# A change to a kernel

A Trainium2 kernel in raw Bass. Each change is traced through the code before it is run; then its result is given, and at the end why.

## The inputs

The reference program's inputs, by name, type and shape:

~~~text
L0_attn_a_x: float32 [2, 1024, 128]
L0_attn_a_ln1_w: float32 [128]
L0_attn_a_ln2_w: float32 [128]
L0_attn_a_w_in: float32 [256, 128]
L0_attn_a_w_gate: float32 [256, 128]
L0_attn_a_a_param: float32 [256]
L0_attn_a_w_a: float32 [256, 256]
L0_attn_a_w_out: float32 [128, 256]
L0_attn_a_w_mlp_gate: float32 [512, 128]
L0_attn_a_w_mlp_up: float32 [512, 128]
L0_attn_a_w_mlp_down: float32 [128, 512]
L0_attn_b_Wq: float32 [128, 128]
L0_attn_b_Wk: float32 [128, 128]
L0_attn_b_Wv: float32 [128, 128]
L0_attn_b_rel_bias_table: float32 [511, 16]
L0_attn_b_ln_gamma: float32 [128]
L0_attn_b_ln_beta: float32 [128]
L0_ffn_wi: float32 [512, 128]
L0_ffn_bi: float32 [512]
L0_ffn_wo: float32 [128, 512]
L0_ffn_bo: float32 [128]
L0_ffn_lora_A: float32 [8, 16, 128]
L0_ffn_lora_B: float32 [8, 512, 16]
L0_ffn_gate_w: float32 [8, 128]
L0_ffn_gate_b: float32 [8]
~~~

## The kernel

This version passes the check below. Parts that the changes do not touch are left out, as marked.

~~~python
import numpy as np
import concourse.bass as bass
from concourse import mybir
from contextlib import ExitStack
FP32 = mybir.dt.float32
BF16 = mybir.dt.bfloat16
ALU = mybir.AluOpType
ACT = mybir.ActivationFunctionType
AXX = mybir.AxisListType.X
P = 128
NB = 2
S = 1024
NT = S // P
HALF = S // 2
TH = NT // 2
BLOCKS = [(b, h) for b in range(NB) for h in range(2)]
REC = 2
FC = 4
NE, RANK = 8, 16
UW = P + NE
NH, HD = 16, 8
GH = 4
GW = GH * HD
NG = NH // GH
GROUPS = NB * NG
BUFS = 3
NPART = 3
STACK = NPART * NPART * HD
DEPTH = STACK + NPART
VW = 32
BIASW = 512
LAST = 510
LN_EPS, RMS_EPS = 1e-5, 1e-6
SCALE = float(P) ** -0.5
UNDERFLOW = -87.336544
N_CONSTS = 5 + NE
ONE_PAIR = float(np.array([0x3F803F80], np.uint32).view(np.float32)[0])
N_REC, N_MLP, N_FFN0, N_ATTN, N_OUT, N_FFN1 = range(6)
# ... lines 39 to 61 stand in the diff
        jobs += [(f"Trec.{b}.{h}", "act") for h in range(2)]
        for kind in ("XI", "G", "A"):
            for x, y in ((0, 0), (0, 1), (1, 0), (1, 1)):
                h, c = (y, x) if kind == "A" else (x, y)
                jobs.append((f"{kind}.{b}.{h}.{c}", "act"))
# ... lines 67 to 71 left out
    for q in range(len(BLOCKS) + 2):
        if q < 4:
            b, h = BLOCKS[q]
            for c in range(FC):
                jobs += [(f"MG.{b}.{h}.{c}", "dve"), (f"MU.{b}.{h}.{c}", "dve")]
        if 1 <= q < 5:
# ... lines 78 to 107 stand in the diff
MAXES = GH * NT
FIRST = 2
EARLY = 10
NEXT_MAXES = [("max", 1, k) for k in range(EARLY, MAXES)]
AFTER_NEXT = [("max", 2, 0), ("turn", 1, 0)] + [("max", 2, k) for k in range(1, EARLY)]
# ... lines 113 to 118 stand in the diff
LOGITS_STEP, ROUTE_STEP = 11, 13
def ring_of(left):
    return (RING_LAST, RING_BEFORE_LAST, RING)[min(left, 2)]
def ring_needs(items, k):
    kind, d, _ = items[k]
    made_from = {"turn": ("max", d, MAXES - 1), "bias_turn": ("bias", d, 0)}.get(kind)
    return max(k - 1, items.index(made_from) + 1 if made_from in items else 0)
def build(nc, x_in, out, w, tab):
    ctx = ExitStack()
    with ctx:
        def sb(name, shape, dt=FP32):
            return ctx.enter_context(nc.sbuf_tensor(name, shape, dt))
        def sem(name):
            return ctx.enter_context(nc.semaphore(name))
# ... lines 133 to 144 left out
        woT = sb("woT", [P, FC, P])
# ... lines 146 to 150 left out
        wqkvT = sb("wqkvT", [P, 3, P])
# ... lines 152 to 155 left out
        ones = sb("ones", [P, P])
        rank_of = sb("rank_of", [P, NE])
        one_pair = sb("one_pair", [P, 1])
        neghalf = sb("neghalf", [P, 2 * TH])
# ... lines 160 to 166 left out
        v_all = x1[:].rearrange("p b t c -> p (b t c)").rearrange("p (g t c) -> p g t c", g=GROUPS, t=NT)
# ... lines 168 to 170 left out
        veps = sb("veps", [P, NB, 2, 2 * TH])
        rstd = sb("rstd", [P, NB, 2, 2 * TH])
        msq = sb("msq", [P, NB, NT])
        hT = sb("hT", [P, NB, S])
        oT = sb("oT", [P, NB, S])
        DENSE = 11 * S
        TAIL = 8 * S
        arena = sb("arena", [P, NB * DENSE + TAIL])
        def carve(start, *shapes):
            tiles_ = []
            for shape in shapes:
                size = 1
                for n in shape:
                    size *= n
                flat = arena[:, start:start + size]
                axes = " ".join(f"a{i}" for i in range(len(shape)))
                tiles_.append(flat.rearrange(f"p ({axes}) -> p {axes}", **{f"a{i}": n for i, n in enumerate(shape)}) if len(shape) > 1 else flat)
                start += size
            return tiles_
        rec, mlp, moe = [], [], []
        for b in range(NB):
# ... lines 192 to 203 stand in the diff
                                                     ("lg", "ls", "ls2", "ex", "key", "pick0", "pick1", "pickd"))
        m1, m2, k1, k2, esum, ersum, e2, val = (sb(n, [P, NB, NT]) for n in ("m1", "m2", "k1", "k2", "esum", "ersum", "e2", "val"))
        cs = sb("cs", [P, NB, P])
        negmax = sb("negmax", [P, BUFS, GH * NT])
        nm_rest = sb("nm_rest", [GH * NT, P])
        nm_part = sb("nm_part", [GH * NT, NPART, P], BF16)
# ... lines 210 to 213 left out
        banks = ctx.enter_context(nc.psum_tensor("banks", [P, 8, HALF], FP32))
        def slot_of(n):
            return banks[:, 2 * (n % 2):2 * (n % 2) + 2, :]
        def score_bank(g, n):
            return banks[:, 4 + (g * STEPS * GH + n) % 3, :]
        pv_bank = banks[:, 7, :]
        w_small = sem("w_small")
        w_rec, w_mlp, w_ffn, w_att, bo2_ready, k_ones = (sem(n) for n in ("w_rec", "w_mlp", "w_ffn", "w_att", "bo2_ready", "k_ones"))
# ... lines 222 to 224 left out
        filled, act_emptied, dve_emptied = sem("filled"), sem("act_emptied"), sem("dve_emptied")
        stats_ready, rstd_ready, norm_ready = sem("stats_ready"), sem("rstd_ready"), sem("norm_ready")
        one_minus_sq, root_ready, y_ready, gate_sig = sem("one_minus_sq"), sem("root_ready"), sem("y_ready"), sem("gate_sig")
        logits_ready, exps_ready, second_ready, exp2_ready = (sem(n) for n in ("logits_ready", "exps_ready", "second_ready", "exp2_ready"))
        h_ready = sem("h_ready")
        qk_high, qk_mid, qk_low = sem("qk_high"), sem("qk_mid"), sem("qk_low")
        qk_stored = [sem(f"qk_stored{b}") for b in range(NB)]
        products_loaded = [[sem(f"products_loaded{n}{h}") for h in range(GH)] for n in range(BUFS)]
        bias_loaded, varying_ready, v_ready = sem("bias_loaded"), sem("varying_ready"), sem("v_ready")
        ring_filled, ring_emptied, negmax_split = sem("ring_filled"), sem("ring_emptied"), sem("negmax_split")
        negmax_loaded = sem("negmax_loaded")
        scores_filled, exp_done, pv_done, pv_out = sem("scores_filled"), sem("exp_done"), sem("pv_done"), sem("pv_out")
# ... lines 237 to 246 left out
        def emptied(name):
            engine, k = EMPTYING[name]
            return (act_emptied if engine == "act" else dve_emptied), k
# ... lines 250 to 255 left out
        def _(sp):
# ... lines 257 to 265 left out
            for dst, src in ((wqkvT[:], rows_of(w["wqkvT"])), (gamma[:], w["gamma"].broadcast_to([P, P])),
                             (beta[:], w["beta"].broadcast_to([P, P])), (t_last[:], w["t_last"].broadcast_to([P, GROUPS * GH]))):
                sp.dma_start(dst, src).then_inc(w_att, 16)
            def store_parts(b):
                for k in range(4):
# ... lines 271 to 277 stand in the diff
                    head = bass.ds(G * GW + h * HD, HD)
                    for i in range(NPART):
                        rows = slice(i * NPART * HD, (i + 1) * NPART * HD)
                        sp.dma_start(qs[rows, buf, h, :], scratch[0, i, head, :].unsqueeze(0).broadcast_to([NPART, HD, S])).then_inc(products_loaded[buf][h], 16)
# ... lines 282 to 287 left out
            def load_bias(G):
                sp.dma_start(bias_raw, bass.AP(tensor=tab.tensor, offset=G * (GH * tab.shape[1]),
                                               ap=[[1, P], [tab.shape[1], GH], [1, BIASW]])).then_inc(bias_loaded, 16)
            def round_(G, n, left):
                if left >= 2:
                    sp.wait_ge(scores_filled, at(G, scores_filled, FIRST * GH))
# ... lines 294 to 312 left out
            for b, h in BLOCKS:
                sp.wait_ge(*emptied(f"R1.{b}.{h}"))
                sp.dma_start(x_tiles(out, b)[:, h * TH:(h + 1) * TH, :], x[:, b, h * TH:(h + 1) * TH, :]).then_inc(stored, 16)
            sp.wait_ge(stored, len(BLOCKS) * 16)
        @block.gpsimd
        def _(pool):
            pool.dma_start(x0[:, 1], x_tiles(x_in, 1)).then_inc(x_loaded[1], 16)
            pool.memset(ident[:], 0.0).then_inc(zeroed, 1)
            pool.memset(neghalf[:], -0.5).then_inc(consts, 1)
            pool.memset(ones[:], 1.0).then_inc(consts, 1)
# ... lines 323 to 328 left out
                               pattern=[[-1, P]], channel_multiplier=1).then_inc(consts, 1)
            pool.wait_ge(consts, N_CONSTS)
# ... lines 331 to 337 stand in the diff
                pool.wait_ge(rstd_ready, 2 * NORM_AT[N_REC, b] + 2)
                for t in range(NT):
                    last = pool.tensor_scalar(z[:, b, t, :], x0[:, b, t, :], mv[:, b, t, 0:1], rstd[:, b, t // TH, t % TH:t % TH + 1],
                                              ALU.subtract, ALU.mult)
                last.then_inc(z_ready, 1)
            for n in (N_MLP, N_FFN0, N_ATTN):
                for b in range(NB):
                    rstds(n, b)
            def v_copy(G, buf):
                pool.tensor_copy(vpg[:, buf, :, :, 0:HD], v_all[:, bass.ds(G, 1), :, :].rearrange("p o t (h d) -> p (o t) h d", d=HD)).then_inc(v_ready, 1)
            pool.wait_ge(*emptied("R0.1.1"))
            pool.memset(vpg, 0.0).then_inc(zeroed, 1)
            pool.wait_ge(zeroed, 2)
            pool.memset(vpg[:, :, :, :, HD:HD + 1], 1.0).then_inc(v_ones, 1)
# ... lines 352 to 355 left out
            pool.wait_ge(w_att, 16 * 4)
            pool.wait_ge(*emptied("V.1.1"))
# ... lines 358 to 363 left out
            def round_(G, n, left):
# ... lines 365 to 370 left out
                pool.drain()
# ... lines 372 to 379 left out
        def _(act):
            for dst, src in ((ln1_w[:], w["ln1_w"]), (a_param[:], w["a_param"]), (ln2_w[:], w["ln2_w"]), (bi[:], w["bi"]), (bo[:], w["bo"])):
                act.dma_start(dst, src).then_inc(w_small, 16)
            def take(name, dst, func=ACT.Identity, signal=None, **kw):
                act.wait_ge(filled, INDEX[name] + 1)
                act.activation(dst, banks[:, BANK[name], :], func, **kw).then_inc(signal or act_emptied, 1)
            def half(tile, h):
                return tile[:, h * HALF:(h + 1) * HALF]
            def ffn(f):
# ... lines 389 to 398 stand in the diff
                for h in range(2):
                    take(f"T{f}.{b}.{h}", half(hT[:, b], h))
            def route(f, b):
                act.wait_ge(logits_ready, NB * f + b + 1)
                act.activation(ex[:, b], ls[:, b], ACT.Exp).then_inc(exps_ready, 1)
                act.wait_ge(second_ready, NB * f + b + 1)
                act.activation(e2[:, b], m2[:, b], ACT.Exp).then_inc(exp2_ready, 1)
            def expand(f, q):
                b, h = BLOCKS[q]
                h0, _, _, _, umT = moe[b]
                for k in range(2):
                    take(f"X{f}.{b}.{h}.{k}", half(umT[:, k, :], h))
                for c in range(FC):
# ... lines 412 to 417 stand in the diff
            for b in range(NB):
                xinT, gT, aT, sT, _ = rec[b]
                for h in range(2):
                    take(f"Trec.{b}.{h}", half(hT[:, b], h), scale=ln1_w[:])
# ... lines 422 to 437 left out
            for q in range(len(BLOCKS) + 1):
                if q < 4:
                    b, h = BLOCKS[q]
                    sg = mlp[b][0]
                    for c in range(FC):
                        k = h * FC + c
                        if k >= 2:
                            act.wait_ge(*emptied(f"MG.{b}.{(k - 2) // FC}.{(k - 2) % FC}"))
                        take(f"MG.{b}.{h}.{c}", sg[:, k % 2, :], ACT.Sigmoid, signal=gate_sig)
                if q >= 1:
                    b, h = BLOCKS[q - 1]
                    take(f"MD.{b}.{h}", half(oT[:, b], h))
            act.wait_ge(bo2_ready, 1)
# ... lines 451 to 469 stand in the diff
            def step(G, g, s):
                if s >= 2 or not (isinstance(G, int) and G == 0):
                    act.wait_ge(pv_done, at(G, pv_done, s - 1))
# ... lines 473 to 479 stand in the diff
                        act.wait_ge(ring_filled, at(G, ring_filled, 0))
                        take_pv(G, 0)
# ... lines 482 to 500 left out
        def _(dve):
            def bank(name, width=HALF):
# ... lines 503 to 511 left out
            def stats_half(n, b, src, h):
                for t in range(h * TH, (h + 1) * TH):
                    dve.bn_stats(stats[:, b, t, :], tile_of(src, b, t))
                dve.drain()
                for t in range(h * TH, (h + 1) * TH):
                    dve.bn_aggr(mv[:, b, t, :], stats[:, b, t, :])
                dve.drain()
                mean, var = mv[:, b, tiles(h), 0], mv[:, b, tiles(h), 1]
                if n == N_MLP:
                    dve.tensor_tensor(msq[:, b, tiles(h)], mean, mean, ALU.mult)
                    dve.drain()
                    dve.scalar_tensor_tensor(out=veps[:, b, h, 0:TH], in0=var, scalar=RMS_EPS, in1=msq[:, b, tiles(h)],
                                             op0=ALU.add, op1=ALU.add).then_inc(stats_ready, 1)
                elif n == N_REC:
                    dve.tensor_scalar(veps[:, b, h, TH:2 * TH], var, 1.0 + RMS_EPS, RMS_EPS * LN_EPS, ALU.mult, ALU.add)
                    dve.drain()
                    dve.tensor_scalar(veps[:, b, h, 0:TH], var, LN_EPS, None, ALU.add).then_inc(stats_ready, 1)
                else:
                    dve.tensor_scalar(veps[:, b, h, 0:TH], var, LN_EPS, None, ALU.add).then_inc(stats_ready, 1)
            def normed_half(n, b, src, h):
                dve.wait_ge(rstd_ready, 2 * NORM_AT[n, b] + h + 1)
                for t in range(h * TH, (h + 1) * TH):
                    r = rstd[:, b, h, TH + t % TH:TH + t % TH + 1] if n == N_REC else rstd[:, b, h, t % TH:t % TH + 1]
                    dst = tile_of(nt, b, t) if src is not o_tok else nt[:, b, t, :].rearrange("p (g c) -> p g c", g=NG)
                    if n == N_MLP:
                        last = dve.tensor_scalar(dst, tile_of(src, b, t), r, None, ALU.mult)
                    else:
                        last = dve.tensor_scalar(dst, tile_of(src, b, t), mv[:, b, t, 0:1], r, ALU.subtract, ALU.mult)
                if n != N_OUT:
                    last.then_inc(norm_ready, 1)
            def norm(n, b, src):
                dve.drain()
                for h in range(2):
                    stats_half(n, b, src, h)
                for h in range(2):
                    normed_half(n, b, src, h)
# ... lines 548 to 559 left out
            def route(f, b):
# ... lines 561 to 580 left out
                um = moe[b][3]
                for j in range(NT // 2):
                    u = bank(f"U{f}.{b}.{j}", 2 * UW).rearrange("p (t c) -> p t c", c=UW)[:, :, 0:P].rearrange("p t (e r) -> p t e r", r=RANK)
                    for k, pick in enumerate((pick0, pickd)):
                        last = dve.tensor_tensor(um[:, k, 2 * j:2 * j + 2, :].rearrange("p t (e r) -> p t e r", r=RANK), u,
# ... lines 586 to 589 left out
                dve.drain()
                dve.reciprocal(ersum[:, b], esum[:, b])
                dve.drain()
                dve.wait_ge(exp2_ready, NB * f + b + 1)
                dve.scalar_tensor_tensor(out=val[:, b], in0=e2[:, b], scalar=1.0, in1=ersum[:, b], op0=ALU.add, op1=ALU.mult)
            def sums(f, q):
                b, h = BLOCKS[q]
                h0, h1, hs, _, _ = moe[b]
                for c in range(FC):
                    name = f"HB{f}.{b}.{h}.{c}"
                    wait_filled(name)
                    dve.tensor_scalar(h1[:, c % 2, :], bank(name), bi[:, c:c + 1], 0.0, ALU.add, ALU.max).then_inc(dve_emptied, 1)
                    dve.wait_ge(*emptied(name))
                    dve.tensor_tensor(hs[:, c, h * HALF:(h + 1) * HALF], h1[:, c % 2, :], h0[:, c, :], ALU.add).then_inc(h_ready, 1)
            def add_ffn(f, q):
                b, h = BLOCKS[q]
                name = f"R{f}.{b}.{h}"
                wait_filled(name)
                for t in range(h * TH, (h + 1) * TH):
# ... lines 609 to 624 stand in the diff
                norm(N_REC, b, x0)
            dve.wait_ge(w_small, 16 * 5)
            dve.tensor_scalar(bo2[:], bo[:], 2.0, None, ALU.mult).then_inc(bo2_ready, 1)
            for b in range(NB):
                xinT, gT, aT, sT, yT = rec[b]
                for c in range(REC):
                    dve.wait_ge(*emptied(f"A.{b}.1.{c}"))
                    dve.tensor_tensor(sT[:, c, :], aT[:, c, :], aT[:, c, :], ALU.mult)
                    dve.drain()
                    dve.tensor_scalar(sT[:, c, :], sT[:, c, :], -1.0, 1.0, ALU.mult, ALU.add).then_inc(one_minus_sq, 1)
                for c in range(REC):
                    dve.wait_ge(root_ready, REC * b + c + 1)
                    dve.tensor_tensor(sT[:, c, :], sT[:, c, :], xinT[:, c, :], ALU.mult)
                    dve.drain()
                    dve.tensor_tensor_scan(yT[:, c, :], aT[:, c, :], sT[:, c, :], 0.0, ALU.mult, ALU.add)
                    dve.drain()
# ... lines 641 to 651 left out
            dve.drain()
            dve.wait_ge(w_ffn, 16 * 5)
            for q in range(len(BLOCKS) + 2):
                if q < 4:
                    b, h = BLOCKS[q]
                    sg, sgu, m_T = mlp[b]
                    for c in range(FC):
                        k = h * FC + c
                        dve.wait_ge(gate_sig, q * FC + c + 1)
                        dve.tensor_tensor(sgu[:, k % 2, :], sg[:, k % 2, :], bank(f"MG.{b}.{h}.{c}"), ALU.mult).then_inc(dve_emptied, 1)
                        wait_filled(f"MU.{b}.{h}.{c}")
                        dve.wait_ge(*emptied(f"MG.{b}.{h}.{c}"))
                        dve.tensor_tensor(m_T[:, c, h * HALF:(h + 1) * HALF], sgu[:, k % 2, :], bank(f"MU.{b}.{h}.{c}"), ALU.mult).then_inc(dve_emptied, 1)
                if q >= 2:
                    b, h = BLOCKS[q - 2]
                    wait_filled(f"Rmlp.{b}.{h}")
                    dve.tensor_tensor(x[:, b, tiles(h), :], x[:, b, tiles(h), :], bank(f"Rmlp.{b}.{h}").rearrange("p (t d) -> p t d", d=P), ALU.add).then_inc(dve_emptied, 1)
# ... lines 669 to 699 stand in the diff
                rows = slot[0:GH * NT, 0, 0:P]
                dve.tensor_copy(nm_part[:, 0, :], rows)
                dve.drain()
                dve.tensor_tensor(nm_rest[:], rows, nm_part[:, 0, :], ALU.subtract).then_inc(ring_emptied, 1)
                dve.drain()
                dve.tensor_copy(nm_part[:, 1, :], nm_rest[:])
                dve.drain()
                dve.tensor_tensor(nm_part[:, 2, :], nm_rest[:], nm_part[:, 1, :], ALU.subtract).then_inc(negmax_split, 1)
            def empty(G, g, item, slot):
                kind, d, k = item
                if kind == "max":
                    max_item(slot, (g + d) % BUFS, k).then_inc(ring_emptied, 1)
                elif kind == "turn":
                    split_negmax(slot)
                elif kind == "bias":
                    dve.tensor_copy(biasT, slot[:, 0, :]).then_inc(ring_emptied, 1)
                elif kind == "bias_turn":
                    dve.tensor_copy(bias_tok[:], slot[:, 0, :].rearrange("p (t g v) -> p t g v", g=GH, v=VW)[:, :, :, 0:HD]).then_inc(ring_emptied, 1)
                else:
                    o = slot.rearrange("p a (t g v) -> p (a t) g v", g=GH, v=VW)
                    dst = o_tok[:, bass.ds(G, 1), :, :].rearrange("p o t (g d) -> p (o t) g d", d=HD)
                    dve.reciprocal(rl[:], o[:, :, :, HD])
                    dve.drain()
                    dve.tensor_tensor(dst, o[:, :, :, 0:HD], rl[:].unsqueeze(3).broadcast_to([P, NT, GH, HD]), ALU.mult).then_inc(ring_emptied, 1)
# ... lines 724 to 732 stand in the diff
                    empty(G, g, item, ring_slot(k))
            def attended_out(b):
# ... lines 735 to 740 stand in the diff
                    dve.tensor_tensor(nt[:, b], nt[:, b], tile[:].unsqueeze(1).broadcast_to([P, NT, P]), op)
                dve.drain()
                dve.tensor_tensor(x[:, b], x[:, b], nt[:, b], ALU.add)
                norm(N_FFN1, b, x)
            with dve.Fori(0, (GROUPS - 2) // BUFS) as i:
                for n in range(BUFS):
                    round_items(i * BUFS + n, n, RING)
            round_items(GROUPS - 2, GROUPS - 2, RING_BEFORE_LAST)
            round_items(GROUPS - 1, GROUPS - 1, RING_LAST[:2])
            attended_out(0)
            attended(0)
# ... lines 752 to 758 stand in the diff
                if BEFORE[name]:
                    pe.wait_ge(*emptied(BEFORE[name]))
            def dense(name, terms):
                begin(name)
                for i, (lhsT, rhs) in enumerate(terms):
                    last = pe.matmul(banks[:, BANK[name], :], lhsT, rhs, start=i == 0, stop=i == len(terms) - 1)
                last.then_inc(filled, 1)
            def flip(name, blocks):
                begin(name)
                for i, src in enumerate(blocks):
                    last = pe.transpose(banks[:, BANK[name], i * P:(i + 1) * P], src, ident[:])
                last.then_inc(filled, 1)
            def half(tile, h):
                return tile[:, h * HALF:(h + 1) * HALF]
            def chunk(tile, c):
                return tile[:, c * P:(c + 1) * P]
            def flip_norm(n, b, prefix):
                for h in range(2):
                    pe.wait_ge(norm_ready, 2 * FLIPPED_AT[n, b] + h + 1)
                    flip(f"{prefix}.{b}.{h}", [nt[:, b, h * TH + i, :] for i in range(TH)])
            def back(src_job, job, b, h):
                pe.wait_ge(*emptied(f"{src_job}.{b}.{h}"))
                flip(f"{job}.{b}.{h}", [chunk(oT[:, b], h * TH + i) for i in range(TH)])
            def logits(f, b):
                for j in range(NT // 2):
                    name = f"U{f}.{b}.{j}"
                    pe.wait_ge(*emptied(f"T{f}.{b}.{j // 2}"))
                    begin(name)
# ... lines 787 to 799 stand in the diff
                            pe.wait_ge(*emptied(f"U{f}.{b}.3"))
                        if f == 1 and q == 1:
                            pe.wait_ge(ring_emptied, at(GROUPS - 1, ring_emptied, len(RING_LAST)))
                        for k in range(2):
                            flip(f"X{f}.{b}.{h}.{k}", [moe[b][3][:, k, h * TH + i, :] for i in range(TH)])
                        base(b, h, 0)
                        base(b, h, 1)
                        pe.wait_ge(*emptied(f"X{f}.{b}.{h}.1"))
                        for c in range(FC):
# ... lines 809 to 826 stand in the diff
                flip_norm(N_REC, b, "Trec")
                pe.wait_ge(w_rec, 16 * 4)
                for h in range(2):
                    pe.wait_ge(*emptied(f"Trec.{b}.{h}"))
# ... lines 831 to 835 left out
                for c in range(REC):
                    for h in range(2):
                        pe.wait_ge(*emptied(f"XI.{b}.{h}.1"))
# ... lines 839 to 848 left out
            for q in range(len(BLOCKS) + 2):
                if q < 4:
                    b, h = BLOCKS[q]
                    pe.wait_ge(*emptied(f"Tmlp.{b}.{h}"))
# ... lines 853 to 855 left out
                if 1 <= q < 5:
                    b, h = BLOCKS[q - 1]
                    pe.wait_ge(*emptied(f"MU.{b}.{h}.{FC - 1}"))
                    dense(f"MD.{b}.{h}", [(mdT[:, c, :], half(mlp[b][2][:, c, :], h)) for c in range(FC)])
                if q >= 2:
                    back("MD", "Rmlp", *BLOCKS[q - 2])
            pe.wait_ge(w_ffn, 16 * 5)
# ... lines 863 to 888 stand in the diff
                if t == 0:
                    pe.wait_ge(products_loaded[buf][h], (G + d - buf) * (16 * 2 * NPART // BUFS) + 16 * 2 * NPART)
                for half_ in range(2):
                    last = pe.matmul(slot[:, half_, :], qs[0:STACK, buf, h, t * P:(t + 1) * P], ks[0:STACK, buf, h, half_ * HALF:(half_ + 1) * HALF],
# ... lines 893 to 896 left out
            def bias_part(G, g, slot):
                pe.wait_ge(varying_ready, at(G, varying_ready, 1))
                for t in range(NT - 1, TH - 1, -1):
                    skip = (NT - 1 - t) * P
                    for h in range(GH):
                        last = pe.matmul(slot[32 * h:32 * h + VW, 0, 0:BIASW - skip], vpg[:, g % BUFS, t, h, :], varying[:, h, skip:BIASW],
                                         start=t == NT - 1, stop=t == TH)
                return last
            def turn_bias(slot):
                for t in range(TH):
                    last = pe.transpose(slot[:, 0, t * P:(t + 1) * P], chunk(biasT, t), ident[:])
                return last
            def turn_out(G, slot):
                pe.wait_ge(pv_out, at(G, pv_out, 2))
                for t in range(NT):
                    last = pe.transpose(slot[:, t // TH, (t % TH) * P:(t % TH + 1) * P], chunk(pvT, t), ident[:])
                return last
            def fill(G, g, item, slot):
                kind, d, k = item
                if kind == "max":
                    last = max_item(G, g, slot, d, k)
                elif kind == "turn":
                    last = turn_maxes(g, slot, d)
                elif kind == "bias":
                    last = bias_part(G, g, slot)
                elif kind == "bias_turn":
                    last = turn_bias(slot)
                else:
                    last = turn_out(G, slot)
                last.then_inc(ring_filled, 1)
            def fill_ahead(k):
                if ring_needs(RING_AHEAD, k) > 0:
                    pe.wait_ge(ring_emptied, ring_needs(RING_AHEAD, k))
                fill(-1, -1, RING_AHEAD[k], slot_of(k))
# ... lines 931 to 933 left out
            def scores(G, g, s, h):
                n = s * GH + h
                if n == 0:
                    pe.wait_ge(negmax_loaded, at(G, negmax_loaded, 16 * NPART))
                if n >= 3 or not (isinstance(G, int) and G == 0):
                    pe.wait_ge(exp_done, at(G, exp_done, n - 2))
# ... lines 940 to 942 left out
            def weigh(G, g, s):
                t, q = s % NT, s // NT
                pe.wait_ge(exp_done, at(G, exp_done, (s + 1) * GH))
                if t == 0:
                    if q == 0:
                        pe.wait_ge(v_ready, at(G, v_ready, 1))
# ... lines 949 to 955 stand in the diff
                scores(G, g, s, 0)
                if len(ring) > 0:
# ... lines 958 to 969 left out
            def beside(items, j):
                share = RING[j * len(RING) // STEPS:(j + 1) * len(RING) // STEPS]
                return [items.index(x) for x in share if x in items]
            def round_(G, g, items):
                def fill_item(k):
                    fill_round(G, g, items, k)
# ... lines 976 to 983 stand in the diff
                step(0, 0, s, fill_ahead, list(range(start, start + share)))
            with pe.Fori(0, (GROUPS - 2) // BUFS) as i:
                for n in range(BUFS):
                    round_(i * BUFS + n, n, RING)
# ... lines 988 to 1000 left out
            pe.wait_ge(*emptied("U1.0.3"))
# ... lines 1002 to 1032 left out
~~~

## The check

Each version is built for the chip and then run in the instruction-level simulator with its race detector on. The run must end, and the outputs must be finite and agree with the reference within bounds. A version can fail by a data race, a semaphore race, a deadlock, NaN or inf, wrong values, a read of memory that it has not written, or a refusal by the build. The simulator fills memory that was never written with NaN and refuses most reads of bytes that still belong to an earlier tile. The race detector takes semaphore waits and drains, with what follows from them, as order. Queue order serves between TensorE's matmuls and transposes, except in the row-tile case below; on another engine it does not order a compute instruction's write after an earlier compute instruction's read, whatever the distance. It also counts as data races, when nothing orders them, two engines on one PSUM bank and 32-partition quadrant, reads included; two matmuls from different row tiles of one tiling mode into one bank and quadrant; and two Pool instructions in which different Q7 cores both read or both write the same 16 partitions, the cores being counted from each operand's start partition. A wait on an engine's compute instruction covers its earlier compute instructions. Most reads of SBUF or PSUM bytes last written under another tensor's name are refused, padding included.

## Change 1, to the kernel above

~~~diff
--- before.py
+++ after.py
@@ -39,23 +39,32 @@
 NORMS = [(n, b) for n in range(4) for b in range(NB)] + [(n, b) for b in range(NB) for n in (N_OUT, N_FFN1)]
 NORM_AT = {nb: i for i, nb in enumerate(NORMS)}
 FLIPPED_AT = {nb: i for i, nb in enumerate(x for x in NORMS if x[0] != N_OUT)}
+ROW1_AFTER = (0, 1)
+QK_BESIDE = 3
 def ffn_order(f):
     def logits(b):
         return [(f"T{f}.{b}.{h}", "act") for h in range(2)] + [(f"U{f}.{b}.{j}", "dve") for j in range(4)]
     jobs = logits(0)
-    for q in range(len(BLOCKS) + 2):
+    for q in range(len(BLOCKS) + 1):
         if q < 4:
             b, h = BLOCKS[q]
             jobs += [(f"X{f}.{b}.{h}.{k}", "act") for k in range(2)]
             jobs += [(f"HA{f}.{b}.{h}.{c}", "act") for c in range(FC)]
+        if f == 0 and q == QK_BESIDE:
+            jobs += q_and_k(0)
+        if q >= 1:
+            jobs.append(("O%d.%d.%d" % (f, *BLOCKS[q - 1]), "act"))
+        if q < 4:
             jobs += [(f"HB{f}.{b}.{h}.{c}", "dve") for c in range(FC)]
-        if 1 <= q < 5:
-            jobs.append(("O%d.%d.%d" % (f, *BLOCKS[q - 1]), "act"))
-        if q == 1:
+        if q >= 1:
+            jobs.append(("R%d.%d.%d" % (f, *BLOCKS[q - 1]), "dve"))
+        if q == ROW1_AFTER[f]:
             jobs += logits(1)
-        if q >= 2:
-            jobs.append(("R%d.%d.%d" % (f, *BLOCKS[q - 2]), "dve"))
     return jobs
+def q_and_k(b):
+    return [(f"Tatt.{b}.{h}", "act") for h in range(2)] + [(f"QK.{b}.{w}.{h}", "dve") for w in range(2) for h in range(2)]
+def values(b):
+    return [(f"V.{b}.{h}", "dve") for h in range(2)] + [(f"CS.{b}", "dve")]
 def dense_order():
     jobs = []
     for b in range(NB):
@@ -78,30 +87,32 @@
             jobs.append(("MD.%d.%d" % BLOCKS[q - 1], "act"))
         if q >= 2:
             jobs.append(("Rmlp.%d.%d" % BLOCKS[q - 2], "dve"))
-    jobs += ffn_order(0)
-    for b in range(NB):
-        jobs += [(f"Tatt.{b}.{h}", "act") for h in range(2)]
-        jobs += [(f"QK.{b}.{w}.{h}", "dve") for w in range(2) for h in range(2)]
-    for b in range(NB):
-        jobs += [(f"V.{b}.{h}", "dve") for h in range(2)]
-        jobs.append((f"CS.{b}", "dve"))
-    return jobs + ffn_order(1)
+    return jobs + ffn_order(0) + values(0) + q_and_k(1) + values(1) + ffn_order(1)
 def assign_banks(order):
-    bank, turn, turns = {}, 0, list(range(8))
+    bank, held, turn, turns = {}, set(), 0, list(range(8))
     for name, _ in order:
+        if name == FIRST_BESIDE_RING:
+            turn, turns = 0, [4, 5, 6, 7]
         if name in IN_LAST_GROUP:
             bank[name] = IN_LAST_GROUP[name]
             turn, turns = 0, [0, 1, 4, 5, 6, 7, 2, 3]
         elif name.startswith("HB"):
             bank[name] = bank["HA" + name[2:]]
+            held.discard(bank[name])
         else:
-            bank[name] = turns[turn % 8]
+            while turns[turn % len(turns)] in held:
+                turn += 1
+            bank[name] = turns[turn % len(turns)]
             turn += 1
+            if name.startswith("HA"):
+                held.add(bank[name])
     return bank
+FIRST_BESIDE_RING = "Tatt.1.0"
 IN_LAST_GROUP = {"T1.0.0": 0, "T1.0.1": 1, "U1.0.0": 2, "U1.0.1": 3, "U1.0.2": 0, "U1.0.3": 1}
 JOBS = dense_order()
 BANK = assign_banks(JOBS)
 INDEX = {name: i for i, (name, _) in enumerate(JOBS)}
+LAST_IN_RING = [[n for n, _ in JOBS[:INDEX[FIRST_BESIDE_RING]] if BANK[n] == k][-1] for k in range(4)]
 EMPTYING = {name: (c, sum(x[1] == c for x in JOBS[: i + 1])) for i, (name, c) in enumerate(JOBS)}
 BEFORE = {name: ([None] + [n for n, _ in JOBS[:i] if BANK[n] == BANK[name]])[-1] for i, (name, _) in enumerate(JOBS)}
 STEPS = 2 * NT
@@ -113,6 +124,7 @@
 RING = NEXT_MAXES[:4] + [("bias", 0, 0), NEXT_MAXES[4], ("bias_turn", 0, 0)] + NEXT_MAXES[5:] + AFTER_NEXT + [("out", 0, 0)]
 RING_AHEAD = [("max", 1, k) for k in range(MAXES)] + AFTER_NEXT
 BESIDE_FIRST = EARLY - 1
+RING_BEFORE = {"Tatt": 6, "QK": 12, "V": 16}
 BIAS_AT = RING.index(("bias", 0, 0))
 RING_BEFORE_LAST = [item for item in RING if item[1] < 2]
 RING_LAST = [item for item in RING if item[1] < 1]
@@ -192,12 +204,14 @@
             rec.append(carve(b * DENSE, *[[REC, S]] * 5))
             mlp.append(carve(b * DENSE, [2, HALF], [2, HALF], [FC, S]))
             moe.append(carve(b * DENSE, [FC, HALF], [2, HALF], [FC, S], [2, NT, P], [2, S]))
-        q_words, pvT, biasT, vpg, qk_rest, qk_words = carve(
-            0, [BUFS * GH * S // 2], [S], [BIASW], [BUFS, NT, GH, VW], [NB, 2, S], [NB * 2 * NPART * S // 2])
-        probs = qk_rest.rearrange("p b w t -> p (b w t)").rearrange("p (n h t) -> p n h t", n=2, h=GH)
-        varying = qk_words[:, 0:GH * BIASW].rearrange("p (h c) -> p h c", h=GH)
+        remains, part_words = [2, S], [2 * NPART * S // 2]
+        q_words, rest_0, words_0 = carve(0, [BUFS * GH * S // 2], remains, part_words)
+        rest_1, words_1, pvT, biasT, vpg = carve(DENSE, remains, part_words, [S], [BIASW], [BUFS, NT, GH, VW])
+        qk_rest = (rest_0, rest_1)
+        qk_part = [m.bitcast(BF16).rearrange("p (w n t) -> p w n t", w=2, n=NPART) for m in (words_0, words_1)]
+        probs = [m.rearrange("p w t -> p (w t)").rearrange("p (h t) -> p h t", h=GH) for m in qk_rest]
+        varying = words_1[:, 0:GH * BIASW].rearrange("p (h c) -> p h c", h=GH)
         qs = q_words.bitcast(BF16).rearrange("p (n h t) -> p n h t", n=BUFS, h=GH)
-        qk_part = qk_words.bitcast(BF16).rearrange("p (b w n t) -> p b w n t", b=NB, w=2, n=NPART)
         k_words, bias_raw = carve(NB * DENSE, [BUFS * GH * S // 2], [GH, BIASW])
         ks = k_words.bitcast(BF16).rearrange("p (n h t) -> p n h t", n=BUFS, h=GH)
         lg, ls, ls2, ex, key, pick0, pick1, pickd = (sb(n, [P, NB, NT, NE]) for n in
@@ -271,7 +285,7 @@
                     which, h = k // 2, k % 2
                     sp.wait_ge(qk_low, 4 * b + k + 1)
                     sp.dma_start(scratch[which, :, b * P:(b + 1) * P, h * HALF:(h + 1) * HALF].rearrange("n p t -> p n t"),
-                                 qk_part[:, b, which, :, h * HALF:(h + 1) * HALF]).then_inc(qk_stored[b], 16)
+                                 qk_part[b][:, which, :, h * HALF:(h + 1) * HALF]).then_inc(qk_stored[b], 16)
                 sp.wait_ge(qk_stored[b], 64)
             def load_products(G, buf):
                 for h in range(GH):
@@ -331,7 +345,8 @@
             def rstds(n, b):
                 for h in range(2):
                     pool.wait_ge(stats_ready, 2 * NORM_AT[n, b] + h + 1)
-                    pool.tensor_tensor(rstd[:, b, h, :], veps[:, b, h, :], neghalf[:], ALU.pow).then_inc(rstd_ready, 1)
+                    width = 2 * TH if n == N_REC else TH
+                    pool.tensor_tensor(rstd[:, b, h, 0:width], veps[:, b, h, 0:width], neghalf[:, 0:width], ALU.pow).then_inc(rstd_ready, 1)
             for b in range(NB):
                 rstds(N_REC, b)
             for b in range(NB):
@@ -389,10 +404,12 @@
                 for q in range(len(BLOCKS) + 1):
                     if q < 4:
                         expand(f, q)
+                    if f == 0 and q == QK_BESIDE:
+                        q_and_k(0)
                     if q >= 1:
                         b, h = BLOCKS[q - 1]
                         take(f"O{f}.{b}.{h}", half(oT[:, b], h), bias=bo2[:])
-                    if q == 1:
+                    if q == ROW1_AFTER[f]:
                         turn_norm(f, 1)
                         route(f, 1)
             def turn_norm(f, b):
@@ -412,6 +429,19 @@
                     if h:
                         act.wait_ge(h_ready, (f * len(BLOCKS) + q - 1) * FC + c + 1)
                     take(f"HA{f}.{b}.{h}.{c}", h0[:, c, :], ACT.Relu, bias=bi[:, c:c + 1])
+            def part_of(b, k, i):
+                return half(qk_part[b][:, k // 2, i, :], k % 2)
+            def mid(b, k):
+                act.wait_ge(*emptied(f"QK.{b}.{k // 2}.{k % 2}"))
+                act.activation(part_of(b, k, 1), half(qk_rest[b][:, k // 2, :], k % 2), ACT.Copy).then_inc(qk_mid, 1)
+            def q_and_k(b):
+                for h in range(2):
+                    take(f"Tatt.{b}.{h}", half(hT[:, b], h))
+                for k in range(4):
+                    take(f"QK.{b}.{k // 2}.{k % 2}", part_of(b, k, 0), ACT.Copy, signal=qk_high)
+                    if k:
+                        mid(b, k - 1)
+                mid(b, 3)
             act.wait_ge(consts, N_CONSTS)
             act.activation(k_words[64:96], one_pair[64:96].broadcast_to([32, BUFS * GH * S // 2]), ACT.Copy).then_inc(k_ones, 1)
             act.wait_ge(w_small, 16 * 5)
@@ -451,19 +481,7 @@
             turn_norm(0, 0)
             route(0, 0)
             ffn(0)
-            def part_of(b, k, i):
-                return half(qk_part[:, b, k // 2, i, :], k % 2)
-            def mid(b, k):
-                act.wait_ge(*emptied(f"QK.{b}.{k // 2}.{k % 2}"))
-                act.activation(part_of(b, k, 1), half(qk_rest[:, b, k // 2, :], k % 2), ACT.Copy).then_inc(qk_mid, 1)
-            for b in range(NB):
-                for h in range(2):
-                    take(f"Tatt.{b}.{h}", half(hT[:, b], h))
-                for k in range(4):
-                    take(f"QK.{b}.{k // 2}.{k % 2}", part_of(b, k, 0), ACT.Copy, signal=qk_high)
-                    if k:
-                        mid(b, k - 1)
-                mid(b, 3)
+            q_and_k(1)
             def take_pv(G, q):
                 act.wait_ge(pv_done, at(G, pv_done, NT * (q + 1)))
                 act.activation(half(pvT, q), pv_bank, ACT.Copy).then_inc(pv_out, 1)
@@ -473,7 +491,7 @@
                 for h in range(GH):
                     n = s * GH + h
                     act.wait_ge(scores_filled, at(G, scores_filled, n + 1))
-                    act.activation(probs[:, s % 2, h, :], score_bank(g, n), ACT.Exp, scale=SCALE).then_inc(exp_done, 1)
+                    act.activation(probs[s % 2][:, h, :], score_bank(g, n), ACT.Exp, scale=SCALE).then_inc(exp_done, 1)
                     if h == GH - 2 and s == 0 and not (isinstance(G, int) and G == 0):
                         take_pv(G - 1, 1)
                     if h == GH - 2 and s == NT:
@@ -609,16 +627,16 @@
                     last = dve.scalar_tensor_tensor(out=x[:, b, t, :], in0=bank(name)[:, (t % TH) * P:(t % TH + 1) * P], scalar=val[:, b, t:t + 1],
                                                     in1=x[:, b, t, :], op0=ALU.mult, op1=ALU.add)
                 last.then_inc(dve_emptied, 1)
-            def ffn(f, after):
-                for q in range(len(BLOCKS) + 2):
+            def ffn(f, beside):
+                for q in range(len(BLOCKS) + 1):
+                    if q in beside:
+                        beside[q]()
                     if q < 4:
                         sums(f, q)
-                    if q in after:
-                        after[q]()
-                    if q == 1:
+                    if q >= 1:
+                        add_ffn(f, q - 1)
+                    if q == ROW1_AFTER[f]:
                         route(f, 1)
-                    if q >= 2:
-                        add_ffn(f, q - 2)
             dve.memset(zero_t[:], 0.0)
             for b in range(NB):
                 dve.wait_ge(x_loaded[b], 16)
@@ -669,31 +687,33 @@
                     if h:
                         norm(N_FFN0, b, x)
             route(0, 0)
-            ffn(0, {})
-            for b in range(NB):
-                norm(N_ATTN, b, x)
             def part_of(b, k, i):
-                return qk_part[:, b, k // 2, i, (k % 2) * HALF:(k % 2 + 1) * HALF]
+                return qk_part[b][:, k // 2, i, (k % 2) * HALF:(k % 2 + 1) * HALF]
             def rest_of(b, k):
-                return qk_rest[:, b, k // 2, (k % 2) * HALF:(k % 2 + 1) * HALF]
+                return qk_rest[b][:, k // 2, (k % 2) * HALF:(k % 2 + 1) * HALF]
             def low(b, k):
                 dve.wait_ge(qk_mid, 4 * b + k + 1)
                 dve.tensor_tensor(part_of(b, k, 2), rest_of(b, k), part_of(b, k, 1), ALU.subtract).then_inc(qk_low, 1)
-            for b in range(NB):
+            def parts(b):
                 for k in range(4):
                     dve.wait_ge(qk_high, 4 * b + k + 1)
                     dve.tensor_tensor(rest_of(b, k), bank(f"QK.{b}.{k // 2}.{k % 2}"), part_of(b, k, 0), ALU.subtract).then_inc(dve_emptied, 1)
                     if k:
                         low(b, k - 1)
                 low(b, 3)
-            dve.wait_ge(w_att, 16 * 4)
-            for b in range(NB):
+            def values(b):
                 for h in range(2):
                     wait_filled(f"V.{b}.{h}")
                     dve.tensor_copy(v_all[:, b * NG:(b + 1) * NG, tiles(h), :], bank(f"V.{b}.{h}").rearrange("p (t g c) -> p g t c", g=NG, c=GW)).then_inc(dve_emptied, 1)
                 wait_filled(f"CS.{b}")
                 dve.tensor_tensor(cs[:, b].rearrange("p (h d) -> p h d", d=HD), bank(f"CS.{b}", P).rearrange("p (h d) -> p h d", d=HD),
                                   t_last[:, b * NH:(b + 1) * NH].unsqueeze(2).broadcast_to([P, NH, HD]), ALU.mult).then_inc(dve_emptied, 1)
+            def row_0():
+                norm(N_ATTN, 0, x)
+                parts(0)
+            ffn(0, {QK_BESIDE: row_0})
+            dve.wait_ge(w_att, 16 * 4)
+            values(0)
             def max_item(slot, buf, k):
                 return dve.tensor_reduce(negmax[:, buf, k:k + 1], slot.rearrange("p a b -> p (a b)"), axis=AXX, op=ALU.max, negate=True)
             def split_negmax(slot):
@@ -724,9 +744,21 @@
                     dve.drain()
                     dve.tensor_tensor(dst[:, 0:TH], dst[:, 0:TH], bias_tok[:], ALU.add)
                     dve.drain()
-            for k, item in enumerate(RING_AHEAD):
-                dve.wait_ge(ring_filled, k + 1)
-                empty(None, -1, item, slot_of(k))
+            def empty_ahead(start, stop):
+                for k in range(start, stop):
+                    dve.wait_ge(ring_filled, k + 1)
+                    empty(None, -1, RING_AHEAD[k], slot_of(k))
+            dve.drain()
+            for h in range(2):
+                stats_half(N_ATTN, 1, x, h)
+            empty_ahead(0, RING_BEFORE["Tatt"] - 2)
+            for h in range(2):
+                normed_half(N_ATTN, 1, x, h)
+            empty_ahead(RING_BEFORE["Tatt"] - 2, RING_BEFORE["QK"])
+            parts(1)
+            empty_ahead(RING_BEFORE["QK"], RING_BEFORE["V"])
+            values(1)
+            empty_ahead(RING_BEFORE["V"], len(RING_AHEAD))
             def round_items(G, g, items, first=0):
                 for k, item in enumerate(items, first):
                     dve.wait_ge(ring_filled, at(G, ring_filled, k + 1))
@@ -735,6 +767,8 @@
                 o = o_tok[:, b * NG:(b + 1) * NG, :, :]
                 dve.tensor_tensor(o, o, cs[:, b].rearrange("p (g c) -> p g c", g=NG).unsqueeze(2).broadcast_to([P, NG, NT, GW]), ALU.add)
                 norm(N_OUT, b, o_tok)
+            def finish_row_1():
+                attended(1)
             def attended(b):
                 for op, tile in ((ALU.mult, gamma), (ALU.add, beta)):
                     dve.drain()
@@ -752,7 +786,7 @@
             route(1, 0)
             round_items(GROUPS - 1, GROUPS - 1, RING_LAST[2:], 2)
             attended_out(1)
-            ffn(1, {0: lambda: attended(1)})
+            ffn(1, {1: finish_row_1})
         @block.tensor
         def _(pe):
             def begin(name):
@@ -787,13 +821,30 @@
                     for i in range(2):
                         last = pe.matmul(banks[:, BANK[name], i * UW:(i + 1) * UW], chunk(hT[:, b], 2 * j + i), agT[:], start=True, stop=True)
                     last.then_inc(filled, 1)
+            def keys_and_queries(b):
+                for which in range(2):
+                    for h in range(2):
+                        pe.wait_ge(*emptied(f"Tatt.{b}.{h}"))
+                        dense(f"QK.{b}.{which}.{h}", [(wqkvT[:, which, :], half(hT[:, b], h))])
+            def values(b):
+                for h in range(2):
+                    name = f"V.{b}.{h}"
+                    begin(name)
+                    for i in range(TH):
+                        last = pe.matmul(banks[:, BANK[name], i * P:(i + 1) * P], chunk(hT[:, b], h * TH + i), wqkvT[:, 2, :], start=True, stop=True)
+                    last.then_inc(filled, 1)
+                begin(f"CS.{b}")
+                pe.wait_ge(*emptied(f"V.{b}.1"))
+                for t in range(NT):
+                    last = pe.matmul(banks[:, BANK[f"CS.{b}"], 0:P], ones[:], v_all[:, b * NG:(b + 1) * NG, t, :], start=t == 0, stop=t == NT - 1)
+                last.then_inc(filled, 1)
             def ffn(f):
                 def base(b, h, c):
                     begin(f"HA{f}.{b}.{h}.{c}")
                     pe.matmul(banks[:, BANK[f"HA{f}.{b}.{h}.{c}"], :], chunk(wiT, c), half(hT[:, b], h), start=True, stop=False, skip_group_check=True)
                 def lora(name, b, h, c, k):
                     pe.matmul(banks[:, BANK[name], :], chunk(bT, c), half(moe[b][4][:, k, :], h), start=False, stop=k == 1, skip_group_check=True).then_inc(filled, 1)
-                for q in range(len(BLOCKS) + 2):
+                for q in range(len(BLOCKS) + 1):
                     if q < 4:
                         b, h = BLOCKS[q]
                         if h == 0:
@@ -809,18 +860,24 @@
                             if c >= 2:
                                 base(b, h, c)
                             lora(f"HA{f}.{b}.{h}.{c}", b, h, c, 0)
+                    if f == 0 and q == QK_BESIDE:
+                        pe.wait_ge(w_att, 16 * 4)
+                        flip_norm(N_ATTN, 0, "Tatt")
+                        keys_and_queries(0)
+                    if q >= 1:
+                        b, h = BLOCKS[q - 1]
+                        pe.wait_ge(h_ready, (f * len(BLOCKS) + q) * FC)
+                        dense(f"O{f}.{b}.{h}", [(woT[:, c, :], half(moe[b][2][:, c, :], h)) for c in range(FC)])
+                    if q < 4:
+                        b, h = BLOCKS[q]
                         for c in range(FC):
                             pe.wait_ge(*emptied(f"HA{f}.{b}.{h}.{c}"))
                             lora(f"HB{f}.{b}.{h}.{c}", b, h, c, 1)
-                    if 1 <= q < 5:
-                        b, h = BLOCKS[q - 1]
-                        pe.wait_ge(h_ready, (f * len(BLOCKS) + q) * FC)
-                        dense(f"O{f}.{b}.{h}", [(woT[:, c, :], half(moe[b][2][:, c, :], h)) for c in range(FC)])
-                    if q == 1:
+                    if q >= 1:
+                        back(f"O{f}", f"R{f}", *BLOCKS[q - 1])
+                    if q == ROW1_AFTER[f]:
                         flip_norm((N_FFN0, N_FFN1)[f], 1, f"T{f}")
                         logits(f, 1)
-                    if q >= 2:
-                        back(f"O{f}", f"R{f}", *BLOCKS[q - 2])
             pe.wait_ge(consts, N_CONSTS)
             for b in range(NB):
                 xinT = rec[b][0]
@@ -863,26 +920,7 @@
             flip_norm(N_FFN0, 0, "T0")
             logits(0, 0)
             ffn(0)
-            pe.wait_ge(w_att, 16 * 4)
-            for b in range(NB):
-                flip_norm(N_ATTN, b, "Tatt")
-                for which in range(2):
-                    for h in range(2):
-                        pe.wait_ge(*emptied(f"Tatt.{b}.{h}"))
-                        dense(f"QK.{b}.{which}.{h}", [(wqkvT[:, which, :], half(hT[:, b], h))])
-            for b in range(NB):
-                for h in range(2):
-                    name = f"V.{b}.{h}"
-                    begin(name)
-                    for i in range(TH):
-                        last = pe.matmul(banks[:, BANK[name], i * P:(i + 1) * P], chunk(hT[:, b], h * TH + i), wqkvT[:, 2, :], start=True, stop=True)
-                    last.then_inc(filled, 1)
-                begin(f"CS.{b}")
-                pe.wait_ge(*emptied(f"V.{b}.1"))
-                for t in range(NT):
-                    last = pe.matmul(banks[:, BANK[f"CS.{b}"], 0:P], ones[:], v_all[:, b * NG:(b + 1) * NG, t, :], start=t == 0, stop=t == NT - 1)
-                last.then_inc(filled, 1)
-            pe.wait_ge(*emptied("CS.1"))
+            values(0)
             def max_item(G, g, slot, d, k):
                 buf = (g + d) % BUFS
                 h, t = k // NT, k % NT
@@ -949,7 +987,7 @@
                     if q or not (isinstance(G, int) and G == 0):
                         pe.wait_ge(pv_out, at(G, pv_out, q))
                 for h in range(GH):
-                    last = pe.matmul(pv_bank[32 * h:32 * h + VW, :], vpg[:, g % BUFS, t, h, :], probs[:, s % 2, h, :],
+                    last = pe.matmul(pv_bank[32 * h:32 * h + VW, :], vpg[:, g % BUFS, t, h, :], probs[s % 2][:, h, :],
                                      start=t == 0, stop=t == NT - 1)
                 last.then_inc(pv_done, 1)
             def step(G, g, s, fill_item, ring):
@@ -976,8 +1014,20 @@
                 for j in range(STEPS):
                     s = FIRST + j
                     step(G + s // STEPS, g + s // STEPS, s % STEPS, fill_item, beside(items, j))
-            for k in range(len(RING_AHEAD) - BESIDE_FIRST):
+            for name in LAST_IN_RING:
+                pe.wait_ge(*emptied(name))
+            for k in range(RING_BEFORE["Tatt"]):
                 fill_ahead(k)
+            flip_norm(N_ATTN, 1, "Tatt")
+            for k in range(RING_BEFORE["Tatt"], RING_BEFORE["QK"]):
+                fill_ahead(k)
+            keys_and_queries(1)
+            for k in range(RING_BEFORE["QK"], RING_BEFORE["V"]):
+                fill_ahead(k)
+            values(1)
+            for k in range(RING_BEFORE["V"], len(RING_AHEAD) - BESIDE_FIRST):
+                fill_ahead(k)
+            pe.wait_ge(*emptied("CS.1"))
             for s in range(FIRST):
                 share = BESIDE_FIRST // FIRST + s * (BESIDE_FIRST % FIRST)
                 start = len(RING_AHEAD) - (BESIDE_FIRST if s == 0 else share)
~~~

### Trace

1. Hunks, in order.
- Job order and banks: `q_and_k(0)` moves inside `ffn_order(0)` at q=3; O, HB and R are reordered; logits of row 1 follow q=0 (f=0) or q=1 (f=1). `held` protects HA banks until HB. From "Tatt.1.0" turns use banks 4 to 7, and `LAST_IN_RING` is new.
- `RING_BEFORE` is new.
- Carve: row 0 holds `q_words, rest_0, words_0`; row 1 holds `rest_1, words_1, pvT, biasT, vpg`. `probs` becomes two tiles and `varying` lies in `words_1`.
- SP: `qk_part[b]` indexing.
- Pool: rstd `width`.
- ACT: `q_and_k` as a function, at q=3 and after the ffn; exp into `probs[s % 2]`.
- DVE: ffn order, `row_0`, `parts`, `values`, `empty_ahead`, `finish_row_1`.
- PE: the matching order, values and keys functions, ring fills between the dense jobs of row 1, `probs[s % 2]`.

2. Does PE fill in INDEX order at f=0, q=3? The jobs are X, HA (row 1, half 1), Tatt.0, QK.0, O of block 2, HB of block 3, R of block 2. PE issues X, HA loras, `flip_norm(N_ATTN, 0, "Tatt")`, `keys_and_queries(0)`, dense O, HB loras, `back`. These agree. ACT does `expand`, `q_and_k(0)`, `take O`. DVE does `beside[q]()`, `sums`, `add_ffn(f, q - 1)`, so `dve_emptied` counts QK, HB, R as the jobs do. At q=0, logits(1) comes last on all engines. The counts close.

3. Is there a deadlock at q=3? DVE `row_0` needs x of row 0, complete after R0.0.1 at q=2. PE reaches Tatt after HA of q=3. Those HA takes wait `h_ready` >= 2*4+c+1, given by `sums(0, 2)`, which precedes `row_0`. No cycle. At f=1, q=1, `finish_row_1` follows the "out" item and `attended_out(1)`, and norm N_FFN1 of row 1 is signalled before the T1.1 flip at the end of q=1. No cycle either.

4. Bank reuse. An HA bank is in `held` until its HB, so Tatt and QK skip the four banks of q=3 and take the other four. From Tatt.1.0, turns are 4 to 7. Ring fills use banks 0 to 3, and `for name in LAST_IN_RING: pe.wait_ge(*emptied(name))` waits for each first. Score banks 4 to 6 and bank 7 wait for `emptied("CS.1")` before step 0. DVE processes 6, then 12, then 16 items as PE fills them; its split at 4 around `normed_half` leaves two unemptied fills, which two slots hold. Closed.

5. Rstd width: the N_REC read uses TH+t, and only N_REC writes that half. Other norms read `t % TH` only. Width 4 suffices, and columns that these norms do not write are no longer read.

6. Arena offsets in fp32 words. moe[b]: h0 0-2048, h1 2048-3072, hs 3072-7168, um 7168-9216, umT 9216-11264. Row 0 now: q_words 3*4*512 = 6144 at 0-6144, rest_0 6144-8192, words_0 8192-11264, exactly DENSE. Row 1: rest_1 0-2048, words_1 2048-5120, pvT 5120-6144, biasT 6144-6656, vpg 6656-9728. Everything fits.

7. Early overlap of row 0: rest_0 and words_0 lie on hs, um and umT of moe[0]. ACT writes `part_of(0, 0, 0)` after QK.0 is filled, which is behind O0.0.1 (q=2) on PE; matmuls complete in order. DVE writes rest_0 after `qk_high`. Ordered. Row 1: vpg's memset waits `emptied("R0.1.1")`, by which time O0.1.1 and every HB of row 1 are done. `parts(1)` also comes after it. Ordered.

8. `varying` now overlays `words_1`, the source of `store_parts(1)`. The pool write must follow that DMA. The SP order of `store_parts(1)` against `load_bias`, and the writer of `varying`, are left out; no verdict rests here.

9. Late overlap of row 0: what does `route(1, 0)` write while attention runs? `um = moe[b][3]` at 7168-9216, with k=0 (`pick0`) covering 7168-8192. In the new carve, `probs[0]` is rest_0 viewed as four heads of 512: h=0 6144, h=1 6656, h=2 7168-7680, h=3 7680-8192. So um k=0 covers exactly heads 2 and 3 of `probs[0]`.

10. Did the old carve have this overlap? Old pvT was at 6144, biasT 7168-7680, vpg 7680-10752, qk_rest 10752-14848. Old um met biasT, free after bias_turn, and vpg. The last group g=7 reads vpg buffer 1, at 8704-9728; um reaches only its t=0..3 (8704-9216). Those are last read by weighs 8 to 11. `ROUTE_STEP` is 13, and ACT's step 13 waits `pv_done` for s-1 = 12 weighs, that is 0 to 11. Old um never touched probs, so nothing in the passing version had to order it against steps 12, 14 or 15.

11. When does the new `probs[0]` finish? Even steps use it. Step 14 writes it by `act.activation(probs[s % 2][:, h, :], ...)`, and weigh 14 reads it as the moving operand. Both belong to the last group.

12. Does DVE hold its um write until then? Its order is `round_items(GROUPS - 1, GROUPS - 1, RING_LAST[:2])`, `attended_out(0)`, `attended(0)`, `route(1, 0)`, then `RING_LAST[2:]`, the "out" item. "Out" follows `pv_out` 2 and so weigh 15. `IN_LAST_GROUP` gives T1.0 and U1.0 banks 0 to 3, clear of score banks and pv_bank, and the names `LOGITS_STEP, ROUTE_STEP = 11, 13` place them before step 14. PE's printed `pe.wait_ge(*emptied("U1.0.3"))` makes PE wait on DVE, not DVE on PE. The um multiply starts from the filled U banks.

13. Could ACT's own order help? Exp 14 follows step 13 on ACT, but DVE's um write comes in parallel with exp 14 and weigh 14. PE reads `probs[0]` with no wait on DVE, and the exp waits only `pv_done` and `scores_filled`. The insertion lines on PE and ACT, and route's middle, are left out; a wait there on the whole last group would close it, yet the old layout had no use for one.

14. Consequence: ACT writes against DVE writes, and PE reads against DVE writes, on SBUF columns 7168-8192 in the last group. Values could also be damaged, since X1.0 later reads um and exp 14 may land over it. The race detector meets the unordered pair first.

15. Weighing: order, bank and count changes close by steps 2 to 5. The leading fault is `probs[0]` moved under row 0's `um`, written by `route(1, 0)` during the last group; the unseen `varying` order is second. The forecast is a data race, with doubt only over the unprinted waits.

Verdict before the run: it fails with a data race (chance of passing: 24 in 100).

### Result

The version failed with a data race.

~~~text
RaceCondition: Single-core race (core 0)
WRITE(arena) without proper synchronization with prior op READ(arena) which is PE instruction #2121, but this WRITE is only synchronized with PE instructions through #2108.
Prior Instruction I-6976 :  PE Matmult out=[dt.float32@banks_set+265728:[[4096, 32], [1, 512]]] in=[dt.float32@arena_set+7168:[[30720, 128], [1, 512]], dt.float32@arena_set+19776:[[30720, 128], [1, 32]]] start_tensor_calc=False stop_tensor_calc=False tile_size=(128, 32) tile_position=(0, 64) 
Current Instruction I-3750 : DVE TensorTensor out=[dt.float32@arena_set+7168:[[30720, 128], [1, 256]]] in=[dt.float32@banks_set+1024:[[4096, 128], [136, 2], [1, 128]], dt.float32@pick0_set:[[128, 128], [1, 16], [0, 16]]] op=AluOpType.mult 
~~~

## Trying a fix

Steps 9 to 14 found it: DVE's I-3750 writes `um` at 7168 from bank 2 while PE's I-6976 (#2121, synchronized only to #2108) reads head 2 of `probs[0]`. Repair: put dead `words_0` under `um`, and `rest_0` under `umT`; an added wait would restrict the overlap.

~~~diff
--- before.py
+++ after.py
@@ -206,5 +206,5 @@
             moe.append(carve(b * DENSE, [FC, HALF], [2, HALF], [FC, S], [2, NT, P], [2, S]))
         remains, part_words = [2, S], [2 * NPART * S // 2]
-        q_words, rest_0, words_0 = carve(0, [BUFS * GH * S // 2], remains, part_words)
+        q_words, words_0, rest_0 = carve(0, [BUFS * GH * S // 2], part_words, remains)
         rest_1, words_1, pvT, biasT, vpg = carve(DENSE, remains, part_words, [S], [BIASW], [BUFS, NT, GH, VW])
         qk_rest = (rest_0, rest_1)
~~~

`words_0` becomes 6144-9216 and `rest_0` 9216-11264, the same total. `um` then covers only row 0's stored parts. `umT` covers `probs[0]`, but its writes wait for X1.0 transposes, likely queued after the last weigh. Early writes follow QK.0, behind O0.0.1 and HB0.0.1 on PE. The left-out order around `varying` was not reported in earlier groups; a fault hidden in the final feed-forward remains the main risk. Chance of passing: 85 in 100.

The patched version passed the check.

The pass confirms that the swap cures the reported race, with no wait added and nothing of the change given up; the patched version was not run on a chip. "(#2121, synchronized only to #2108)" needs care: #2121 is PE's read, and the synchronization through #2108 is that of DVE's write. That the X1.0 transposes follow the last weigh was guessed from left-out lines; the pass agrees with it.

## Why change 1 failed

The rule is the check's: waits and drains, with what follows from them, make order between engines. Before the change no such order was needed here, since the probabilities lay outside every word of row 0's `um`. The Trainium skill's architecture overview calls unsynchronised access to the same memory a real hazard, so a chip could weigh with overwritten probabilities.

The trace in hindsight. The forecast was right, with the right cause. Steps 9 to 13 decided it, by three points that hold: the overlap with heads 2 and 3, the late use at step 14, and DVE running `route(1, 0)` before the "out" item.

Steps 12 and 13 leaned on left-out insertion lines and route's middle; the message shows that no sufficient wait stands there. Step 8 left the `varying` order open; the patched version keeps that overlay and the check accepts it. The collision of ACT's write with DVE's in step 14 was not reported by the run.

To carry over. When a carve of a shared arena is rearranged, recompute the word ranges of every view of it, including those of the next phase that starts early, and for each new overlap in which one side writes, find what orders it against the other side's reads and writes: a wait, a drain, what follows from them, or queue order where that serves.
